# A change to a kernel

A Trainium2 kernel in Tile. Each change is traced through the code before it is run; then its result is given, and at the end why.

## The inputs

From the reference program:

~~~python
kernel_name = 'mk_conv_preact_d2_conv_nchw128_7b6f99'
~~~

The reference program's inputs, by name, type and shape:

~~~text
x: float32 [16, 128, 64, 64]
L0_conv_w_is: float32 [512, 128]
L0_conv_b_is: float32 [512]
L0_conv_w_ss: float32 [512, 128, 2]
L0_conv_b_ss: float32 [512]
L1_conv_pre_w: float32 [4, 128]
L1_conv_pre_b: float32 [4]
L1_conv_q_weights: float32 [2, 4, 3]
L1_conv_post_w: float32 [128, 4]
L1_conv_post_b: float32 [128]
~~~

## The kernel

This version passes the check below.

~~~python
import math
from contextlib import ExitStack
import numpy as np
import concourse.bass as bass
import concourse.tile as tile
from concourse import mybir
from concourse.masks import make_identity
from concourse._compat import with_exitstack
F32 = mybir.dt.float32
AF = mybir.ActivationFunctionType
ALU = mybir.AluOpType
PSUM = bass.MemoryType.PSUM
P = 128
NB = 16
NH = 64
NW = 64
SLOTS = 32
PAIRS = SLOTS // 2
NC = PAIRS * NB
RING = 40
ROWS = 4
BLOCK = ROWS * NW
LEAST = 128
AHEAD = RING - SLOTS
BAND = NW + 1
NSTEP = BAND + NW + SLOTS - 1
EPS = 1e-5
ROUND = 12582912.0
TWO_PI = float(np.nextafter(np.float32(2.0 * math.pi), np.float32(0.0)))
GO, GF, GI, GG = 0, 1, 2, 3
FUNC = {GO: AF.Sigmoid, GF: AF.Sigmoid, GI: AF.Sigmoid, GG: AF.Tanh}
ORDER = (GF, GI, GG, GO)
def constants():
    group = np.kron(np.eye(32), np.full((4, 4), 0.25))
    signs = [(1, 1 - 2 * (s >> 2 & 1), 1 - 2 * (s >> 1 & 1), 1 - 2 * (s & 1)) for s in range(8)]
    bits = np.array([[i >> (3 - w) & 1 for w in range(4)] for i in range(16)])
    expand = np.zeros((16, 16))
    angle = np.zeros((4, 16))
    shift = np.zeros((16, 1))
    for s, sg in enumerate(signs):
        for j in range(16):
            n = int(np.dot(sg, bits[j])) % 4
            expand[2 * s, j] = (1, 0, -1, 0)[n] / 8
            expand[2 * s + 1, j] = (0, 1, 0, -1)[n] / 8
        angle[:, 2 * s] = angle[:, 2 * s + 1] = np.array(sg) / 4
        shift[2 * s] = 0.25
    mask = np.kron(np.eye(8), np.ones((16, 1)))
    src = np.arange(16)
    for w in range(4):
        c, t = 8 >> w, 8 >> ((w + 2) % 4)
        src = np.array([src[i ^ t] if i & c else src[i] for i in range(16)])
    sign = np.zeros((4, 16))
    for i in range(16):
        sign[:, src[i]] = 1 - 2 * bits[i]
    wide = np.concatenate([group, np.tile(expand, (8, 1)), mask, np.tile(shift, (8, 1))], axis=1)
    four = np.concatenate([angle, np.tile(angle, (1, 8)), np.tile(sign, (1, 8))], axis=1)
    return wide.astype(np.float32), four.astype(np.float32)
@with_exitstack
def kernel_body(
    ctx: ExitStack,
    tc: tile.TileContext,
    x: bass.AP,
    w_is: bass.AP,
    b_is: bass.AP,
    w_ss: bass.AP,
    b_ss: bass.AP,
    pre_w: bass.AP,
    pre_b: bass.AP,
    q_weights: bass.AP,
    post_w: bass.AP,
    post_b: bass.AP,
    wide: bass.AP,
    four: bass.AP,
    out: bass.AP,
):
    nc = tc.nc
    xv = x.rearrange("b c h w -> b c (h w)")
    ov = out.rearrange("b c h w -> b c (h w)")
    const = ctx.enter_context(tc.tile_pool(name="const", bufs=1))
    dram = ctx.enter_context(tc.tile_pool(name="dram", bufs=1, space=bass.MemoryType.DRAM))
    ring = const.tile([P, RING // ROWS, NB, BLOCK], F32, name="ring")
    NLOW = NH - RING
    low = dram.tile([NB, P, NLOW * NW], F32, name="low")
    wide_sb = const.tile([P, 153], F32, name="wide_sb")
    group = wide_sb[:, 0:128]
    expand = wide_sb[:, 128:144]
    mask = wide_sb[:, 144:152]
    shift = wide_sb[:, 152:153]
    mean1 = const.tile([P, NB], F32, name="mean1")
    rstd1 = const.tile([P, NB], F32, name="rstd1")
    mean2 = const.tile([P, NB], F32, name="mean2")
    rstd2 = const.tile([P, NB], F32, name="rstd2")
    NG2 = NH // 4
    stats = const.tile([P, NB, NG2, 6], F32, name="stats")
    w_theta = const.tile([P, 128], F32, name="w_theta")
    w_image = const.tile([P, NB, 48], F32, name="w_image")
    b_image = const.tile([P, NB], F32, name="b_image")
    b_theta = const.tile([P, 1], F32, name="b_theta")
    w_amp = const.tile([P, 2, 128], F32, name="w_amp")
    w_out = const.tile([P, 128], F32, name="w_out")
    b_out = const.tile([P, 1], F32, name="b_out")
    def block(r):
        return (r + AHEAD if r < SLOTS else r - SLOTS) // ROWS
    def finish_stats(pool, psum, stats, mean, rstd, which):
        mv = pool.tile([P, NB, 2], F32, name=f"mv{which}", tag="gn_mv")
        for b in range(NB):
            nc.vector.bn_aggr(mv[:, b, :], stats[:, b].rearrange("p g s -> p (g s)"))
        ps = psum.tile([P, NB], F32, name=f"gm{which}", tag="small")
        nc.tensor.matmul(ps, lhsT=group, rhs=mv[:, :, 0], start=True, stop=True)
        nc.vector.tensor_copy(mean, ps)
        var = pool.tile([P, NB], F32, name=f"var{which}", tag="gn_var")
        nc.vector.tensor_sub(var, mv[:, :, 0], mean)
        nc.vector.tensor_mul(var, var, var)
        nc.vector.tensor_add(var, var, mv[:, :, 1])
        ps = psum.tile([P, NB], F32, name=f"gv{which}", tag="small")
        nc.tensor.matmul(ps, lhsT=group, rhs=var, start=True, stop=True)
        nc.vector.tensor_scalar_add(var, ps, EPS)
        sd = pool.tile([P, NB], F32, name=f"sd{which}", tag="gn_sd")
        nc.scalar.activation(sd, var, AF.Sqrt)
        r0 = pool.tile([P, NB], F32, name=f"r0{which}", tag="gn_r0")
        nc.vector.reciprocal(r0, sd)
        nc.vector.tensor_mul(sd, r0, r0)
        nc.vector.tensor_mul(sd, sd, var)
        nc.vector.tensor_scalar(sd, sd, -0.5, 1.5, ALU.mult, ALU.add)
        nc.vector.tensor_mul(rstd, r0, sd)
    with ExitStack() as scan:
        wpool = scan.enter_context(tc.tile_pool(name="wpool", bufs=1))
        wxT = wpool.tile([P, 512], F32, name="wxT")
        w0T = wpool.tile([P, 512], F32, name="w0T")
        w1T = wpool.tile([P, 512], F32, name="w1T")
        wsT = wpool.tile([P, 512], F32, name="wsT")
        bias = wpool.tile([P, 4], F32, name="bias")
        hinv = wpool.tile([P, NH], F32, name="hinv")
        cinv = wpool.tile([P, NH], F32, name="cinv")
        small = scan.enter_context(tc.tile_pool(name="small", bufs=2))
        ps_small = scan.enter_context(tc.tile_pool(name="ps_small", bufs=1, space=PSUM))
        def inv_step(j):
            ps = ps_small.tile([P, 4], F32, name=f"inv_ps{j}", tag="small")
            for g in range(4):
                nc.tensor.matmul(
                    ps[:, g : g + 1],
                    lhsT=wsT[:, g * 128 : (g + 1) * 128],
                    rhs=hinv[:, j : j + 1],
                    start=True,
                    stop=True,
                )
            yield
            gt = small.tile([P, 4], F32, name=f"inv_g{j}", tag="inv_g")
            nc.vector.tensor_add(gt, ps, bias)
            ac = small.tile([P, 4], F32, name=f"inv_a{j}", tag="inv_a")
            nc.scalar.activation(ac[:, 0:3], gt[:, 0:3], AF.Sigmoid)
            nc.scalar.activation(ac[:, 3:4], gt[:, 3:4], AF.Tanh)
            yield
            ig = small.tile([P, 1], F32, name=f"inv_i{j}", tag="inv_i")
            nc.vector.tensor_mul(ig, ac[:, GI : GI + 1], ac[:, GG : GG + 1])
            nc.vector.scalar_tensor_tensor(
                cinv[:, j + 1 : j + 2], cinv[:, j : j + 1], ac[:, GF : GF + 1], ig, ALU.mult, ALU.add
            )
            th = small.tile([P, 1], F32, name=f"inv_t{j}", tag="inv_t")
            nc.scalar.activation(th, cinv[:, j + 1 : j + 2], AF.Tanh)
            yield
            nc.vector.tensor_mul(hinv[:, j + 1 : j + 2], th, ac[:, GO : GO + 1])
        with ExitStack() as prep:
            pp = prep.enter_context(tc.tile_pool(name="prep", bufs=1))
            rest_pool = prep.enter_context(tc.tile_pool(name="rest", bufs=2))
            ps_prep = prep.enter_context(tc.tile_pool(name="ps_prep", bufs=2, space=PSUM))
            wx_n = pp.tile([P, 4, P], F32, name="wx_n")
            ws_n = pp.tile([P, 4, 2 * P], F32, name="ws_n")
            nc.scalar.dma_start(out=wx_n, in_=w_is.rearrange("(g o) c -> o g c", o=P))
            nc.scalar.dma_start(out=ws_n, in_=w_ss.rearrange("(g o) c k -> o g (c k)", o=P))
            b0 = pp.tile([P, 4], F32, name="b0")
            b1 = pp.tile([P, 4], F32, name="b1")
            nc.scalar.dma_start(out=b0, in_=b_is.rearrange("(g o) -> o g", o=P))
            nc.scalar.dma_start(out=b1, in_=b_ss.rearrange("(g o) -> o g", o=P))
            nc.scalar.dma_start(out=wide_sb, in_=wide)
            four_sb = pp.tile([4, 272], F32, name="four_sb")
            nc.scalar.dma_start(out=four_sb, in_=four)
            qw = pp.tile([P, 24], F32, name="qw")
            nc.scalar.dma_start(
                out=qw, in_=q_weights.rearrange("l w a -> (l w a)").partition_broadcast(P)
            )
            prew = pp.tile([4, P], F32, name="prew")
            preb = pp.tile([4, 1], F32, name="preb")
            postT = pp.tile([4, P], F32, name="postT")
            nc.scalar.dma_start(out=prew, in_=pre_w)
            nc.scalar.dma_start(out=preb, in_=pre_b.rearrange("(w one) -> w one", one=1))
            nc.scalar.dma_start(out=postT, in_=post_w.rearrange("o w -> w o"))
            nc.scalar.dma_start(out=b_out, in_=post_b.rearrange("(o one) -> o one", one=1))
            ident = pp.tile([P, P], F32, name="ident")
            make_identity(nc, ident)
            for g in range(4):
                for n, (dst, src) in enumerate(
                    ((wxT, wx_n[:, g, :]), (w0T, ws_n[:, g, 0::2]), (w1T, ws_n[:, g, 1::2]))
                ):
                    tp = ps_prep.tile([P, P], F32, name=f"tp{g}_{n}", tag="tp")
                    nc.tensor.transpose(tp, src, ident)
                    nc.scalar.copy(dst[:, g * 128 : (g + 1) * 128], tp)
            nc.vector.tensor_add(wsT, w0T, w1T)
            nc.vector.tensor_add(bias, b0, b1)
            nc.vector.memset(hinv[:, 0:1], 0.0)
            nc.vector.memset(cinv[:, 0:1], 0.0)
            q3 = qw.rearrange("p (n a) -> p a n", a=3)
            ang = pp.tile([P, 2, 3, 8], F32, name="ang")
            nc.vector.tensor_add(ang[:, 1, 0, :], q3[:, 0, :], q3[:, 2, :])
            nc.vector.tensor_sub(ang[:, 1, 1, :], q3[:, 0, :], q3[:, 2, :])
            nc.vector.tensor_copy(ang[:, 1, 2, :], q3[:, 1, :])
            nc.vector.tensor_scalar(
                ang[:, 0], ang[:, 1], 1.0 / (4.0 * math.pi), 0.25, ALU.mult, ALU.add
            )
            nc.vector.tensor_scalar_mul(ang[:, 1], ang[:, 1], 1.0 / (4.0 * math.pi))
            rnd = pp.tile([P, 2, 3, 8], F32, name="rnd")
            nc.vector.tensor_scalar(rnd, ang, ROUND, ROUND, ALU.add, ALU.subtract)
            nc.vector.tensor_sub(ang, ang, rnd)
            trig = pp.tile([P, 2, 3, 8], F32, name="trig")
            nc.scalar.activation(trig, ang, AF.Sin, scale=TWO_PI)
            co = pp.tile([P, 8, 8], F32, name="co")
            nc.vector.tensor_mul(co[:, 0], trig[:, 0, 0, :], trig[:, 0, 2, :])
            nc.vector.tensor_mul(co[:, 1], trig[:, 1, 0, :], trig[:, 0, 2, :])
            nc.vector.tensor_mul(co[:, 2], trig[:, 0, 1, :], trig[:, 1, 2, :])
            nc.vector.tensor_mul(co[:, 3], trig[:, 1, 1, :], trig[:, 1, 2, :])
            nc.vector.tensor_scalar_mul(co[:, 4:8], co[:, 0:4], -1.0)
            tp = ps_prep.tile([P, 16], F32, name="wt_ps", tag="tp")
            nc.tensor.matmul(tp, lhsT=prew, rhs=four_sb[:, 0:16], start=True, stop=True)
            nc.gpsimd.memset(w_image, 0.0)
            for j in range(8):
                nc.scalar.copy(w_theta[:, 16 * j : 16 * j + 16], tp)
            tp = ps_prep.tile([P, 1], F32, name="bt_ps", tag="tp")
            nc.tensor.matmul(tp, lhsT=four_sb[:, 16:144], rhs=preb, start=True, stop=True)
            nc.vector.tensor_add(b_theta, tp, shift)
            tp = ps_prep.tile([P, P], F32, name="wo_ps", tag="tp")
            nc.tensor.matmul(tp, lhsT=four_sb[:, 144:272], rhs=postT, start=True, stop=True)
            nc.scalar.copy(w_out, tp)
            cur = pp.tile([P, 2, 16], F32, name="amp_in")
            nc.vector.tensor_copy(cur[:, 0], expand)
            nc.vector.memset(cur[:, 1], 0.0)
            def rotate(s, l, w):
                d = pp.tile([P, 2, 16], F32, name=f"amp{l}{w}", tag=f"amp{w % 2}")
                n = 4 * l + w
                A, B, D, E, _nA, nB, nD, nE = (co[:, i, n : n + 1] for i in range(8))
                sv = s.rearrange("p c (h q l) -> p c h q l", q=2, l=8 >> w)
                dv = d.rearrange("p c (h q l) -> p c h q l", q=2, l=8 >> w)
                sm = s.rearrange("p c (h q l) -> p (c h) q l", q=2, l=8 >> w)
                dm = d.rearrange("p c (h q l) -> p (c h) q l", q=2, l=8 >> w)
                nc.vector.tensor_scalar_mul(d, s, A)
                def add(to, by, of):
                    nc.vector.scalar_tensor_tensor(to, of, by, to, ALU.mult, ALU.add)
                add(dm[:, :, 0], nD, sm[:, :, 1])
                add(dm[:, :, 1], D, sm[:, :, 0])
                for q in range(2):
                    add(dv[:, 0, :, q], (B, nB)[q], sv[:, 1, :, q])
                    add(dv[:, 1, :, q], (nB, B)[q], sv[:, 0, :, q])
                    add(dv[:, 0, :, q], E, sv[:, 1, :, 1 - q])
                    add(dv[:, 1, :, q], nE, sv[:, 0, :, 1 - q])
                return d
            def cnot(s, c, t):
                d = pp.tile([P, 2, 16], F32, name=f"cnot{c}", tag=f"amp{c % 2}")
                for ri in range(2):
                    sv = s[:, ri].rearrange("p (a b c d) -> p a b c d", a=2, b=2, c=2)
                    dv = d[:, ri].rearrange("p (a b c d) -> p a b c d", a=2, b=2, c=2)
                    def at(v, cv, tv):
                        k = [slice(None)] * 5
                        k[1 + c] = cv
                        if tv is not None:
                            k[1 + t] = tv
                        return v[tuple(k)]
                    nc.vector.tensor_copy(at(dv, 0, None), at(sv, 0, None))
                    nc.vector.tensor_copy(at(dv, 1, 0), at(sv, 1, 1))
                    nc.vector.tensor_copy(at(dv, 1, 1), at(sv, 1, 0))
                return d
            def circuit(cur):
                for w in range(4):
                    cur = rotate(cur, 0, w)
                    yield
                for w in range(4):
                    cur = cnot(cur, w, (w + 1) % 4)
                    yield
                for w in range(4):
                    cur = rotate(cur, 1, w)
                    yield
                flat = cur.rearrange("p c a -> p (c a)")
                for g in range(8):
                    nc.vector.tensor_scalar_mul(
                        w_amp[:, g // 4, 32 * (g % 4) : 32 * (g % 4) + 32], flat, mask[:, g : g + 1]
                    )
                yield
            steps = circuit(cur)
            for b in range(NB):
                n = SLOTS * NW
                for k0, k1, at in ((AHEAD // ROWS, RING // ROWS, 0), (0, AHEAD // ROWS, n)):
                    nc.sync.dma_start(
                        out=ring[:, k0:k1, b, :],
                        in_=xv[b, :, at : at + (k1 - k0) * BLOCK].rearrange("c (k n) -> c k n", n=BLOCK),
                    )
                rest = rest_pool.tile([P, NLOW * NW], F32, name=f"rest{b}", tag="rest")
                nc.sync.dma_start(out=rest, in_=xv[b, :, RING * NW :])
                for k in range(RING // ROWS):
                    nc.vector.bn_stats(stats[:, b, k, :], ring[:, k, b, :])
                for k in range(NLOW // ROWS):
                    nc.vector.bn_stats(
                        stats[:, b, RING // ROWS + k, :], rest[:, k * BLOCK : (k + 1) * BLOCK]
                    )
                for j in (2 * b, 2 * b + 1):
                    for _ in inv_step(j):
                        pass
                next(steps, None)
            finish_stats(pp, ps_small, stats, mean1, rstd1, 1)
        work = scan.enter_context(tc.tile_pool(name="work", bufs=1))
        ps_gate = scan.enter_context(tc.tile_pool(name="ps_gate", bufs=7, space=PSUM))
        hst = [work.tile([P, 2, NC], F32, name=f"hst{i}") for i in range(2)]
        cst = work.tile([P, 2, NC], F32, name="cst")
        xns = [work.tile([P, 2, NC], F32, name=f"xn{i}") for i in range(2)]
        dst = [work.tile([P, 2, NC], F32, name=f"diff{i}") for i in range(2)]
        edge = work.tile([P, NW, NB], F32, name="edge")
        none = work.tile([P, NB], F32, name="none")
        nc.gpsimd.memset(none, 0.0)
        for v in (*hst, cst, *xns, *dst):
            nc.gpsimd.memset(v, 0.0)
        origin = ring[:, 0, 0, 0:1]
        def active(t):
            return max(0, t - BAND - NW + 1), min(t + 1, SLOTS)
        def columns(t):
            lo, hi = active(t)
            return lo // 2 * NB, (hi + 1) // 2 * NB
        def wide(t):
            a, b = columns(t)
            a, b = max(0, min(a, b - LEAST)), max(b, min(NC, a + LEAST))
            return a, b
        def diagonal(t, band, q, j0, j1):
            j = j0
            while j < j1:
                odd = (j + AHEAD // 2 * (1 - band)) % 2
                n = 1 if odd or j + 1 == j1 else (j1 - j) // 2 * 2
                r = 2 * j + q + AHEAD * (1 - band)
                at = r // ROWS * NB * BLOCK + r % ROWS * NW + t - BAND * band - 2 * j - q
                dims = [[BLOCK, NB]]
                if n > 1:
                    dims = [[NB * BLOCK - ROWS, n // 2], [2 * NW - 2, 2]] + dims
                yield j, n, bass.AP(origin.tensor, origin.offset + at, [list(origin.ap[0])] + dims)
                j += n
        def slots(t, band):
            return max(0, t - BAND * band - NW + 1), min(SLOTS, t - BAND * band + 1)
        def over(v, n):
            if n == 1:
                return v
            return v.unsqueeze(1).unsqueeze(1).to_broadcast([P, n // 2, 2, NB])
        def by_pairs(v, q, j, n):
            v = v[:, q, j * NB : (j + n) * NB]
            return v if n == 1 else v.rearrange("p (k h i) -> p k h i", h=2, i=NB)
        def normalised(t):
            xn = xns[t % 2]
            for band in range(2):
                s0, s1 = slots(t, band)
                j0, j1 = max(0, s0 - 1 + s0 % 2) // 2, (s1 + 1) // 2
                for j, n, x0 in diagonal(t, band, 0, j0, j1):
                    nc.gpsimd.tensor_sub(by_pairs(xn, 0, j, n), x0, over(mean1, n))
                j0, j1 = s0 // 2, s1 // 2
                uppers = diagonal(t, band, 0, j0, j1)
                for (j, n, lower), (_, _, upper) in zip(diagonal(t, band, 1, j0, j1), uppers):
                    nc.gpsimd.tensor_sub(by_pairs(xn, 1, j, n), lower, upper)
            a, b = columns(t)
            v = xn[:, :, a:b].rearrange("p q (j i) -> p q j i", i=NB)
            n = (b - a) // NB
            r = rstd1.unsqueeze(1).unsqueeze(1).to_broadcast([P, 2, n, NB])
            nc.gpsimd.tensor_mul(v, v, r)
        def gate_ps(t):
            a, b = wide(t)
            ps = {}
            for g in ORDER:
                ps[g] = ps_gate.tile([P, 2, NC], F32, name=f"ps{t}_{g}", tag="gate")
                nc.tensor.matmul(
                    ps[g][:, :, a:b],
                    lhsT=wxT[:, g * 128 : (g + 1) * 128],
                    rhs=xns[t % 2][:, :, a:b],
                    start=True,
                    stop=True,
                )
            return ps
        def one_slot(v, s):
            j = s // 2 * NB
            return v[:, s % 2, j : j + NB]
        def begin(copy, v, s, of, r):
            copy(one_slot(v, s), of[:, r : r + 1].to_broadcast([P, NB]))
        def differences(t, now, diff):
            a, b = columns(t)
            nc.vector.tensor_sub(diff[:, 1, a:b], now[:, 1, a:b], now[:, 0, a:b])
            if a == 0:
                above = edge[:, t - BAND, :] if BAND <= t < BAND + NW else none
                nc.gpsimd.tensor_sub(diff[:, 0, 0:NB], above, now[:, 0, 0:NB])
            a1 = max(a, NB)
            if a1 < b:
                nc.gpsimd.tensor_sub(diff[:, 0, a1:b], now[:, 1, a1 - NB : b - NB], now[:, 0, a1:b])
        def residual(t, new):
            for band in range(2):
                s0, s1 = slots(t, band)
                for q in range(2):
                    j0, j1 = (s0 + 1 - q) // 2, (s1 + 1 - q) // 2
                    for j, n, x1 in diagonal(t, band, q, j0, j1):
                        nc.gpsimd.tensor_add(x1, x1, by_pairs(new, q, j, n))
            for g in range(NG2):
                if t == 4 * g + 3 + (NW - 1 if 4 * g < SLOTS else BAND + NW - 1 - SLOTS):
                    waiting.extend((g, i) for i in range(NB))
                    if 4 * g < NLOW:
                        nc.sync.dma_start(
                            out=low[:, :, 4 * g * NW : (4 * g + 4) * NW].rearrange("b c n -> c b n"),
                            in_=ring[:, block(4 * g)],
                        )
        def statistics(n):
            for _ in range(min(len(waiting), n)):
                g, i = waiting.pop(0)
                q = block(4 * g)
                nc.vector.bn_stats(stats[:, i, g, :], ring[:, q, i, :])
                if i == NB - 1 and 4 * g < NLOW:
                    nc.sync.dma_start(
                        out=ring[:, q],
                        in_=xv[:, :, (RING + 4 * g) * NW : (RING + 4 * g + 4) * NW].rearrange(
                            "b c n -> c b n"
                        ),
                    )
        def step(t, ps):
            a, b = columns(t)
            a0, b0 = wide(t)
            now, new, diff = hst[t % 2], hst[(t + 1) % 2], dst[t % 2]
            inv = inv_step(SLOTS + t) if t < NH - 1 - SLOTS else iter(())
            def product(g, half, w, rhs):
                nc.tensor.matmul(
                    ps[g][:, half, a0:b0],
                    lhsT=w[:, g * 128 : (g + 1) * 128],
                    rhs=rhs[:, a0:b0],
                    start=False,
                    stop=True,
                    skip_group_check=True,
                )
            def add(g):
                v = ps[g][:, 1, a:b]
                nc.vector.tensor_add(v, v, both[g][:, a:b])
            def activate(g):
                to = act[GG] if g == GG else ps[g]
                nc.scalar.activation(
                    to[:, :, a:b], ps[g][:, :, a:b], FUNC[g], bias=bias[:, g : g + 1]
                )
            differences(t, now, diff)
            for g in ORDER:
                product(g, 0, wsT, now[:, 0])
            next(inv, None)
            statistics(6)
            if t:
                residual(t - 1, now)
            if t + 2 < NSTEP:
                normalised(t + 2)
            both = {}
            for g in ORDER:
                both[g] = work.tile([P, NC], F32, name=f"both{t}_{g}", tag=f"both{g}")
                nc.scalar.copy(both[g][:, a:b], ps[g][:, 0, a:b])
            act = {g: ps[g] for g in ORDER}
            act[GG] = work.tile([P, 2, NC], F32, name=f"g{t}", tag="g")
            for g in (GF, GI):
                product(g, 1, w1T, diff[:, 1])
            for g in (GF, GI):
                product(g, 0, w0T, diff[:, 0])
            for g in (GG, GO):
                product(g, 1, w1T, diff[:, 1])
                product(g, 0, w0T, diff[:, 0])
            add(GF)
            activate(GF)
            add(GI)
            activate(GI)
            next(inv, None)
            add(GG)
            activate(GG)
            c = cst[:, :, a:b]
            nc.vector.tensor_mul(c, c, act[GF][:, :, a:b])
            add(GO)
            activate(GO)
            next(inv, None)
            later = gate_ps(t + 1) if t + 1 < NSTEP else None
            ig = act[GI][:, :, a:b]
            nc.vector.tensor_mul(ig, ig, act[GG][:, :, a:b])
            th = act[GG]
            for q in range(2):
                nc.vector.tensor_add(c[:, q], c[:, q], ig[:, q])
                nc.scalar.activation(th[:, q, a:b], c[:, q], AF.Tanh)
            fresh = [
                (s, SLOTS * band + s)
                for band in range(2)
                for s in [t + 1 - BAND * band]
                if 0 <= s < SLOTS
            ]
            for q in range(2):
                nc.vector.tensor_mul(new[:, q, a:b], th[:, q, a:b], act[GO][:, q, a:b])
                for s, r in fresh:
                    if s % 2 == q:
                        begin(nc.vector.tensor_copy, new, s, hinv, r)
                        begin(nc.scalar.copy, cst, s, cinv, r)
            next(inv, None)
            if SLOTS - 1 <= t < SLOTS - 1 + NW:
                nc.gpsimd.tensor_copy(edge[:, t - SLOTS + 1, :], one_slot(new, SLOTS - 1))
            return later
        waiting = []
        begin(nc.gpsimd.tensor_copy, hst[0], 0, hinv, 0)
        begin(nc.gpsimd.tensor_copy, cst, 0, cinv, 0)
        with tc.manual_schedule():
            normalised(0)
            normalised(1)
            ps = gate_ps(0)
            for t in range(NSTEP):
                ps = step(t, ps)
            residual(NSTEP - 1, hst[NSTEP % 2])
        for g, i in waiting:
            nc.vector.bn_stats(stats[:, i, g, :], ring[:, block(4 * g), i, :])
        finish_stats(small, ps_small, stats, mean2, rstd2, 2)
        nc.vector.tensor_mul(
            w_image[:, :, 16:32],
            w_theta[:, 0:16].unsqueeze(1).to_broadcast([P, NB, 16]),
            rstd2.unsqueeze(2).to_broadcast([P, NB, 16]),
        )
        mr = small.tile([P, NB], F32, name="mr", tag="gn_var")
        nc.vector.tensor_mul(mr, mean2, rstd2)
        ps = ps_small.tile([P, NB], F32, name="mr_ps", tag="small")
        nc.tensor.matmul(ps, lhsT=w_theta, rhs=mr, start=True, stop=True)
        nc.vector.tensor_sub(b_image, b_theta.to_broadcast([P, NB]), ps)
    lowp = ctx.enter_context(tc.tile_pool(name="lowp", bufs=2))
    trp = ctx.enter_context(tc.tile_pool(name="trp", bufs=2))
    ps_t = ctx.enter_context(tc.tile_pool(name="ps_t", bufs=2, space=PSUM))
    ps_a = ctx.enter_context(tc.tile_pool(name="ps_a", bufs=1, space=PSUM))
    ps_o = ctx.enter_context(tc.tile_pool(name="ps_o", bufs=1, space=PSUM))
    def image(b):
        lt = lowp.tile([P, NLOW * NW], F32, name=f"low{b}", tag="low")
        nc.sync.dma_start(out=lt, in_=low[b])
        at = [lt[:, 512 * k : 512 * k + 512] for k in range(NLOW // 8)]
        for k in range(NLOW // 8, 8):
            q = block(8 * k)
            at.append(ring[:, q : q + 2, b, :])
        return lt, at
    def angles(b, at):
        th = ps_t.tile([P, 512], F32, name=f"theta{b}", tag="theta")
        for h in range(2):
            for j in range(4):
                nc.tensor.matmul(
                    th[32 * j : 32 * j + 32, :],
                    lhsT=w_image[:, b, 16 - 16 * h : 48 - 16 * h],
                    rhs=at[2 * j + h],
                    start=(h == 0),
                    stop=(h == 1),
                    tile_position=(0, 32 * j),
                )
        y = trp.tile([P, 512], F32, name=f"y{b}", tag="y")
        nc.scalar.activation(y, th, AF.Identity, bias=b_image[:, b : b + 1])
        r = trp.tile([P, 512], F32, name=f"r{b}", tag="r")
        nc.vector.tensor_scalar(r, y, ROUND, ROUND, ALU.add, ALU.subtract)
        nc.vector.tensor_sub(y, y, r)
        tr = trp.tile([P, 512], F32, name=f"tr{b}", tag="tr")
        nc.scalar.activation(tr, y, AF.Sin, scale=TWO_PI)
        return tr
    def squares(b, tr):
        sq = []
        for h in range(2):
            am = ps_a.tile([P, 512], F32, name=f"am{b}_{h}", tag=f"am{h}")
            nc.tensor.matmul(am, lhsT=w_amp[:, h, :], rhs=tr, start=True, stop=True)
            s = trp.tile([P, 512], F32, name=f"sq{b}_{h}", tag=f"sq{h}")
            nc.scalar.activation(s, am, AF.Square)
            sq.append(s)
        return sq
    def finish(b, lt, at, sq):
        for h in range(2):
            po = [ps_o.tile([P, 512], F32, name=f"po{b}_{h}_{j}", tag=f"po{j}") for j in range(4)]
            for j in range(4):
                k = 32 * j
                nc.tensor.matmul(
                    po[j],
                    lhsT=w_out[k : k + 32, :],
                    rhs=sq[h][k : k + 32, :],
                    start=True,
                    stop=True,
                    tile_position=(k, 0),
                )
            for j in range(4):
                x1 = at[4 * h + j]
                y = po[j]
                if len(x1.shape) == 3:
                    y = y.rearrange("p (k n) -> p k n", n=BLOCK)
                nc.vector.scalar_tensor_tensor(x1, y, b_out, x1, ALU.add, ALU.add)
        nc.sync.dma_start(out=ov[b, :, 0 : NLOW * NW], in_=lt)
        for r0, r1 in ((NLOW, SLOTS), (SLOTS, NH)):
            q = block(r0)
            nc.sync.dma_start(
                out=ov[b, :, r0 * NW : r1 * NW].rearrange("c (k n) -> c k n", n=BLOCK),
                in_=ring[:, q : q + (r1 - r0) // ROWS, b, :],
            )
    before = None
    for b in range(NB):
        lt, at = image(b)
        tr = angles(b, at)
        if before is not None:
            finish(*before)
        before = (b, lt, at, squares(b, tr))
    finish(*before)
_INS = [
    "x",
    "L0_conv_w_is",
    "L0_conv_b_is",
    "L0_conv_w_ss",
    "L0_conv_b_ss",
    "L1_conv_pre_w",
    "L1_conv_pre_b",
    "L1_conv_q_weights",
    "L1_conv_post_w",
    "L1_conv_post_b",
]
def kernel(**inputs):
    import concourse.bacc as _bacc
    from concourse.bass_utils import run_bass_kernel_spmd as _run
    nc = _bacc.Bacc("TRN2", target_bir_lowering=False, num_devices=1)
    arrays, args = {}, []
    wide, four = constants()
    given = [(name, np.ascontiguousarray(inputs[name])) for name in _INS]
    for name, a in given + [("wide", wide), ("four", four)]:
        arrays[f"in_{name}_dram"] = a
        args.append(
            nc.dram_tensor(
                f"in_{name}_dram", a.shape, mybir.dt.from_np(a.dtype), kind="ExternalInput"
            ).ap()
        )
    args.append(nc.dram_tensor("out_0_dram", (NB, P, NH, NW), F32, kind="ExternalOutput").ap())
    with tile.TileContext(nc) as tc:
        kernel_body(tc, *args)
    r = _run(nc, [arrays], core_ids=[0])
    return r.results[0]["out_0_dram"]
~~~

## The check

Each version is built for the chip and then run in the instruction-level simulator with its race detector on. The run must end, and the outputs must be finite and agree with the reference within bounds. A version can fail by a data race, a semaphore race, a deadlock, NaN or inf, wrong values, a read of memory that it has not written, or a refusal by the build. The simulator fills memory that was never written with NaN and refuses most reads of bytes that still belong to an earlier tile. Tile gives a tile its slot at its first write; tiles of one tag take their slots in the order in which the code first writes them, while other ready work may be reordered; a deadlock over slots is found when the kernel is built. The race detector takes semaphore waits and drains, with what follows from them, as order. Queue order serves between TensorE's matmuls and transposes, except in the row-tile case below; on another engine it does not order a compute instruction's write after an earlier compute instruction's read, whatever the distance. It also counts as data races, when nothing orders them, two engines on one PSUM bank and 32-partition quadrant, reads included; two matmuls from different row tiles of one tiling mode into one bank and quadrant; and two Pool instructions in which different Q7 cores both read or both write the same 16 partitions, the cores being counted from each operand's start partition. A wait on an engine's compute instruction covers its earlier compute instructions. Most reads of SBUF or PSUM bytes last written under another tensor's name are refused, padding included.

## Change 1, to the kernel above

~~~diff
--- before.py
+++ after.py
@@ -20,6 +20,8 @@
 RING = 40
 ROWS = 4
 BLOCK = ROWS * NW
+CHUNK = 2 * BLOCK
+EARLY = 24
 LEAST = 128
 AHEAD = RING - SLOTS
 BAND = NW + 1
@@ -101,10 +103,9 @@
     b_out = const.tile([P, 1], F32, name="b_out")
     def block(r):
         return (r + AHEAD if r < SLOTS else r - SLOTS) // ROWS
-    def finish_stats(pool, psum, stats, mean, rstd, which):
-        mv = pool.tile([P, NB, 2], F32, name=f"mv{which}", tag="gn_mv")
-        for b in range(NB):
-            nc.vector.bn_aggr(mv[:, b, :], stats[:, b].rearrange("p g s -> p (g s)"))
+    def channel_stats(mv, b, n):
+        nc.vector.bn_aggr(mv[:, b, :], stats[:, b, 0:n].rearrange("p g s -> p (g s)"))
+    def finish_stats(pool, psum, mv, mean, rstd, which):
         ps = psum.tile([P, NB], F32, name=f"gm{which}", tag="small")
         nc.tensor.matmul(ps, lhsT=group, rhs=mv[:, :, 0], start=True, stop=True)
         nc.vector.tensor_copy(mean, ps)
@@ -133,6 +134,7 @@
         hinv = wpool.tile([P, NH], F32, name="hinv")
         cinv = wpool.tile([P, NH], F32, name="cinv")
         small = scan.enter_context(tc.tile_pool(name="small", bufs=2))
+        gates = scan.enter_context(tc.tile_pool(name="gates", bufs=1))
         ps_small = scan.enter_context(tc.tile_pool(name="ps_small", bufs=1, space=PSUM))
         def inv_step(j):
             ps = ps_small.tile([P, 4], F32, name=f"inv_ps{j}", tag="small")
@@ -145,24 +147,23 @@
                     stop=True,
                 )
             yield
-            gt = small.tile([P, 4], F32, name=f"inv_g{j}", tag="inv_g")
-            nc.vector.tensor_add(gt, ps, bias)
             ac = small.tile([P, 4], F32, name=f"inv_a{j}", tag="inv_a")
-            nc.scalar.activation(ac[:, 0:3], gt[:, 0:3], AF.Sigmoid)
-            nc.scalar.activation(ac[:, 3:4], gt[:, 3:4], AF.Tanh)
+            for g in ORDER:
+                nc.scalar.activation(
+                    ac[:, g : g + 1], ps[:, g : g + 1], FUNC[g], bias=bias[:, g : g + 1]
+                )
             yield
-            ig = small.tile([P, 1], F32, name=f"inv_i{j}", tag="inv_i")
-            nc.vector.tensor_mul(ig, ac[:, GI : GI + 1], ac[:, GG : GG + 1])
-            nc.vector.scalar_tensor_tensor(
-                cinv[:, j + 1 : j + 2], cinv[:, j : j + 1], ac[:, GF : GF + 1], ig, ALU.mult, ALU.add
-            )
+            ig = small.tile([P, 2], F32, name=f"inv_i{j}", tag="inv_i")
+            nc.gpsimd.tensor_mul(ig[:, 0:1], ac[:, GF : GF + 1], cinv[:, j : j + 1])
+            nc.gpsimd.tensor_mul(ig[:, 1:2], ac[:, GI : GI + 1], ac[:, GG : GG + 1])
+            nc.gpsimd.tensor_add(cinv[:, j + 1 : j + 2], ig[:, 0:1], ig[:, 1:2])
             th = small.tile([P, 1], F32, name=f"inv_t{j}", tag="inv_t")
             nc.scalar.activation(th, cinv[:, j + 1 : j + 2], AF.Tanh)
             yield
-            nc.vector.tensor_mul(hinv[:, j + 1 : j + 2], th, ac[:, GO : GO + 1])
+            nc.gpsimd.tensor_mul(hinv[:, j + 1 : j + 2], th, ac[:, GO : GO + 1])
         with ExitStack() as prep:
             pp = prep.enter_context(tc.tile_pool(name="prep", bufs=1))
-            rest_pool = prep.enter_context(tc.tile_pool(name="rest", bufs=2))
+            rest_pool = prep.enter_context(tc.tile_pool(name="rest", bufs=6))
             ps_prep = prep.enter_context(tc.tile_pool(name="ps_prep", bufs=2, space=PSUM))
             wx_n = pp.tile([P, 4, P], F32, name="wx_n")
             ws_n = pp.tile([P, 4, 2 * P], F32, name="ws_n")
@@ -213,7 +214,7 @@
             nc.vector.tensor_sub(ang, ang, rnd)
             trig = pp.tile([P, 2, 3, 8], F32, name="trig")
             nc.scalar.activation(trig, ang, AF.Sin, scale=TWO_PI)
-            co = pp.tile([P, 8, 8], F32, name="co")
+            co = gates.tile([P, 8, 8], F32, name="co")
             nc.vector.tensor_mul(co[:, 0], trig[:, 0, 0, :], trig[:, 0, 2, :])
             nc.vector.tensor_mul(co[:, 1], trig[:, 1, 0, :], trig[:, 0, 2, :])
             nc.vector.tensor_mul(co[:, 2], trig[:, 0, 1, :], trig[:, 1, 2, :])
@@ -230,11 +231,11 @@
             tp = ps_prep.tile([P, P], F32, name="wo_ps", tag="tp")
             nc.tensor.matmul(tp, lhsT=four_sb[:, 144:272], rhs=postT, start=True, stop=True)
             nc.scalar.copy(w_out, tp)
-            cur = pp.tile([P, 2, 16], F32, name="amp_in")
+            cur = gates.tile([P, 2, 16], F32, name="amp_in")
             nc.vector.tensor_copy(cur[:, 0], expand)
             nc.vector.memset(cur[:, 1], 0.0)
             def rotate(s, l, w):
-                d = pp.tile([P, 2, 16], F32, name=f"amp{l}{w}", tag=f"amp{w % 2}")
+                d = gates.tile([P, 2, 16], F32, name=f"amp{l}{w}", tag=f"amp{w % 2}")
                 n = 4 * l + w
                 A, B, D, E, _nA, nB, nD, nE = (co[:, i, n : n + 1] for i in range(8))
                 sv = s.rearrange("p c (h q l) -> p c h q l", q=2, l=8 >> w)
@@ -253,7 +254,7 @@
                     add(dv[:, 1, :, q], nE, sv[:, 0, :, 1 - q])
                 return d
             def cnot(s, c, t):
-                d = pp.tile([P, 2, 16], F32, name=f"cnot{c}", tag=f"amp{c % 2}")
+                d = gates.tile([P, 2, 16], F32, name=f"cnot{c}", tag=f"amp{c % 2}")
                 for ri in range(2):
                     sv = s[:, ri].rearrange("p (a b c d) -> p a b c d", a=2, b=2, c=2)
                     dv = d[:, ri].rearrange("p (a b c d) -> p a b c d", a=2, b=2, c=2)
@@ -284,6 +285,8 @@
                     )
                 yield
             steps = circuit(cur)
+            mv1 = pp.tile([P, NB, 2], F32, name="mv1")
+            done = 0
             for b in range(NB):
                 n = SLOTS * NW
                 for k0, k1, at in ((AHEAD // ROWS, RING // ROWS, 0), (0, AHEAD // ROWS, n)):
@@ -291,19 +294,19 @@
                         out=ring[:, k0:k1, b, :],
                         in_=xv[b, :, at : at + (k1 - k0) * BLOCK].rearrange("c (k n) -> c k n", n=BLOCK),
                     )
-                rest = rest_pool.tile([P, NLOW * NW], F32, name=f"rest{b}", tag="rest")
-                nc.sync.dma_start(out=rest, in_=xv[b, :, RING * NW :])
-                for k in range(RING // ROWS):
-                    nc.vector.bn_stats(stats[:, b, k, :], ring[:, k, b, :])
-                for k in range(NLOW // ROWS):
-                    nc.vector.bn_stats(
-                        stats[:, b, RING // ROWS + k, :], rest[:, k * BLOCK : (k + 1) * BLOCK]
-                    )
-                for j in (2 * b, 2 * b + 1):
-                    for _ in inv_step(j):
+                of = [ring[:, k : k + 2, b, :] for k in range(0, RING // ROWS, 2)]
+                for k in range(RING * NW, NH * NW, CHUNK):
+                    rest = rest_pool.tile([P, CHUNK], F32, name=f"rest{b}_{k}", tag="rest")
+                    nc.sync.dma_start(out=rest, in_=xv[b, :, k : k + CHUNK])
+                    of.append(rest)
+                for k, v in enumerate(of):
+                    nc.vector.bn_stats(stats[:, b, k, :], v)
+                channel_stats(mv1, b, len(of))
+                while done * NB < EARLY * (b + 1):
+                    for _ in inv_step(done):
                         pass
-                next(steps, None)
-            finish_stats(pp, ps_small, stats, mean1, rstd1, 1)
+                    done += 1
+            finish_stats(pp, ps_small, mv1, mean1, rstd1, 1)
         work = scan.enter_context(tc.tile_pool(name="work", bufs=1))
         ps_gate = scan.enter_context(tc.tile_pool(name="ps_gate", bufs=7, space=PSUM))
         hst = [work.tile([P, 2, NC], F32, name=f"hst{i}") for i in range(2)]
@@ -420,7 +423,7 @@
             a, b = columns(t)
             a0, b0 = wide(t)
             now, new, diff = hst[t % 2], hst[(t + 1) % 2], dst[t % 2]
-            inv = inv_step(SLOTS + t) if t < NH - 1 - SLOTS else iter(())
+            inv = inv_step(EARLY + t) if t < NH - 1 - EARLY else iter(())
             def product(g, half, w, rhs):
                 nc.tensor.matmul(
                     ps[g][:, half, a0:b0],
@@ -442,6 +445,8 @@
             for g in ORDER:
                 product(g, 0, wsT, now[:, 0])
             next(inv, None)
+            if t > SLOTS:
+                next(steps, None)
             statistics(6)
             if t:
                 residual(t - 1, now)
@@ -464,7 +469,6 @@
             activate(GF)
             add(GI)
             activate(GI)
-            next(inv, None)
             add(GG)
             activate(GG)
             c = cst[:, :, a:b]
@@ -507,7 +511,10 @@
             residual(NSTEP - 1, hst[NSTEP % 2])
         for g, i in waiting:
             nc.vector.bn_stats(stats[:, i, g, :], ring[:, block(4 * g), i, :])
-        finish_stats(small, ps_small, stats, mean2, rstd2, 2)
+        mv2 = small.tile([P, NB, 2], F32, name="mv2")
+        for b in range(NB):
+            channel_stats(mv2, b, NG2)
+        finish_stats(small, ps_small, mv2, mean2, rstd2, 2)
         nc.vector.tensor_mul(
             w_image[:, :, 16:32],
             w_theta[:, 0:16].unsqueeze(1).to_broadcast([P, NB, 16]),
@@ -518,14 +525,14 @@
         ps = ps_small.tile([P, NB], F32, name="mr_ps", tag="small")
         nc.tensor.matmul(ps, lhsT=w_theta, rhs=mr, start=True, stop=True)
         nc.vector.tensor_sub(b_image, b_theta.to_broadcast([P, NB]), ps)
-    lowp = ctx.enter_context(tc.tile_pool(name="lowp", bufs=2))
+    lowp = ctx.enter_context(tc.tile_pool(name="lowp", bufs=3))
     trp = ctx.enter_context(tc.tile_pool(name="trp", bufs=2))
     ps_t = ctx.enter_context(tc.tile_pool(name="ps_t", bufs=2, space=PSUM))
     ps_a = ctx.enter_context(tc.tile_pool(name="ps_a", bufs=1, space=PSUM))
     ps_o = ctx.enter_context(tc.tile_pool(name="ps_o", bufs=1, space=PSUM))
     def image(b):
         lt = lowp.tile([P, NLOW * NW], F32, name=f"low{b}", tag="low")
-        nc.sync.dma_start(out=lt, in_=low[b])
+        nc.gpsimd.dma_start(out=lt, in_=low[b])
         at = [lt[:, 512 * k : 512 * k + 512] for k in range(NLOW // 8)]
         for k in range(NLOW // 8, 8):
             q = block(8 * k)
@@ -534,7 +541,7 @@
     def angles(b, at):
         th = ps_t.tile([P, 512], F32, name=f"theta{b}", tag="theta")
         for h in range(2):
-            for j in range(4):
+            for j in (2, 3, 1, 0):
                 nc.tensor.matmul(
                     th[32 * j : 32 * j + 32, :],
                     lhsT=w_image[:, b, 16 - 16 * h : 48 - 16 * h],
@@ -548,9 +555,8 @@
         r = trp.tile([P, 512], F32, name=f"r{b}", tag="r")
         nc.vector.tensor_scalar(r, y, ROUND, ROUND, ALU.add, ALU.subtract)
         nc.vector.tensor_sub(y, y, r)
-        tr = trp.tile([P, 512], F32, name=f"tr{b}", tag="tr")
-        nc.scalar.activation(tr, y, AF.Sin, scale=TWO_PI)
-        return tr
+        nc.scalar.activation(y, y, AF.Sin, scale=TWO_PI)
+        return y
     def squares(b, tr):
         sq = []
         for h in range(2):
~~~

### Trace

1. The hunks, in order.
- `CHUNK = 512` and `EARLY = 24` are added.
- `bn_aggr` moves into `channel_stats`, and `finish_stats` takes `mv`.
- A `gates` pool (bufs=1) is opened in `scan`.
- `inv_step` loses `inv_g`, reads the `small` PSUM bank from ScalarE, widens `inv_i` to two columns, and moves its products to Pool.
- `rest` goes to 6 slots.
- `co`, `amp_in`, `amp*` and `cnot*` move from `pp` to `gates`.
- `mv1` appears; the prep loop uses 512-wide `bn_stats` and runs only `EARLY` inverse steps.
- `step` starts `inv_step(EARLY + t)`, advances `steps` when `t > SLOTS`, and drops one `next(inv, None)`.
- `mv2` appears after the scan.
- `lowp` goes to 3 slots, and the `low[b]` load moves to the Pool queue.
- `angles` reorders its column tiles and takes Sin in place in `y`.

2. Statistics in prep. `of` holds five views `ring[:, k : k + 2, b, :]` (k = 0, 2, 4, 6, 8), each [128, 2, 256], so 512 values. Then k runs 2560, 3072, 3584 for three `rest` chunks of 512. That makes eight groups of equal count covering 40 + 24 rows. `channel_stats(mv1, b, 8)` reads `stats[:, b, 0:8]`, and all eight are written just before. The second use passes `NG2` = 16 groups of 256, written by `statistics` and the tail loop. No group is read unwritten.

3. Are the `rest` slots safe? They take 6 × 2048 = 12288 bytes, where two tiles of 6144 stood, so the total is the same. Each tile is written by a DMA and read by one `bn_stats`, and the slot release follows that read.

4. SBUF during the scan, in bytes padded to 32.
- const: 163840 + 640 + 256 + 6144 + 512 + 3072 + 64 + 32 + 1024 + 512 + 32 = 176128.
- wpool: 8192 + 32 + 256 + 256 = 8736.
- gates: 256 + 128 + 128 + 128 = 640.
- small: (32 × 3 + 64 × 3 + 128) × 2 = 832.
- work: 4096 × 4 for hst, xn, diff and edge, plus 2048 for cst, 64, 4096 for both, and 2048 for g, giving 24640.
- The sum is 210976, against the about 208 KiB that the Trainium skill's SBUF page leaves usable.
- The image phase has 176128 + lowp 18432 + trp (y, r, sq0, sq1) 16384 = 210944. Both phases fit.

5. Does the circuit outlive its operands? `rotate` reads `co` and `cur`, now in `gates`, which stays open through the scan. `mask` is in `const`. The generator yields 4 + 4 + 4 + 1 = 13 times. It is advanced at t = 33 to 45, and NSTEP = 65 + 64 + 31 = 160, so `w_amp` is filled before `squares`. `prep` has closed by then, but nothing of `pp` is touched in it.

6. Are the new Pool operands legal? `ig`, `ac`, `cinv`, `th` and `hinv` are all SBUF. The only PSUM read in `inv_step` is `nc.scalar.activation(ac[:, g : g + 1], ps[:, g : g + 1], ...)`, which ScalarE may make. All Pool operands span 128 partitions from 0, so each core stays on its own 16 partitions.

7. The prep inverse steps. `while done * NB < EARLY * (b + 1)`: at b = 0, done 0 and 1 satisfy 0 < 24 and 16 < 24, giving two steps. At b = 1, 32 < 48 gives one, and done is 3. At b = 15 the bound is 384 = 24 × 16, so done ends at 24. Steps j = 0 to 23 run to exhaustion by `for _ in inv_step(done)`, including the last `tensor_mul`. So `hinv` and `cinv` columns 0 to 24 are written.

8. The scan inverse steps. `inv_step` still has three `yield` lines: after the matmuls, after the gate activations, and after `nc.scalar.activation(th, ...)`. That is four segments, and the fourth is `nc.gpsimd.tensor_mul(hinv[:, j + 1 : j + 2], th, ac[:, GO : GO + 1])`. Four `next` calls are needed to reach its end.

9. How many calls remain in `step`? One stands after the `wsT` products, one after `activate(GO)`, and one after the `fresh` loop. The one after `activate(GI)` is removed. Three remain. Call 1 runs the matmuls, call 2 the four activations, and call 3 `ig`, `cinv` and `th`, stopping at the third `yield`. The generator is then dropped; closing it at a `yield` runs no further statement.

10. Does anything else advance it? `next(steps, None)` advances `circuit`, not `inv`. `inv` is local to `step` and is rebound each trip. So the fourth segment is never issued in the scan.

11. Real columns. At t = 0, j = 24: the matmul reads `hinv[:, 24:25]`, which is written; `cinv[:, 25]` is written; `hinv[:, 25]` is not. At t = 1, j = 25: `rhs=hinv[:, j : j + 1]` reads column 25. Who writes it? `memset(hinv[:, 0:1], 0.0)` covers column 0 and prep covers 1 to 24. No line writes column 25 to 63. The matmul at t = 1 therefore reads SBUF bytes that were never written. A middle trip, t = 20, reads column 44, and the last, t = 38, reads column 62; both are equally unwritten.

12. Could those bytes hold finite values from another tile? `wpool` is opened after `const` and before `prep`, and nothing released earlier lies beneath it. The fill is NaN, so `inv_ps25` would be NaN, then `ac` and `cinv[:, 26]`. Independently, `begin(nc.vector.tensor_copy, new, s, hinv, r)` with r = t + 1 reads column 25 at t = 24 and would put NaN into `hst`.

13. The remaining places.
- The order `(2, 3, 1, 0)` keeps each column tile in its own 32 output partitions, and `start=(h == 0)` still leads in each quadrant. The Trainium skill's PSUM page makes the zero region per bank and quadrant, so the groups do not clear each other.
- `nc.scalar.activation(y, y, AF.Sin, ...)` is elementwise in place, with no later use of the old value.
- The load of `low[b]` on the Pool queue depends on the tracked stores to the `low` tile.

14. Weighing. The space sums, the moved pools and the tile order hold. The lost fourth resumption is fixed by program text on every schedule. It is met at the second scan step, before any output exists. The forecast is a read of never-written memory in `hinv[:, 25]`, with NaN as its consequence if the read is let through.

Verdict before the run: it reads memory that it has not written, or goes out of bounds (chance of passing: 3 in 100).

### Result

The version read memory that it had not written, or went out of bounds.

~~~text
RuntimeError: Attempt to read data for sbuf tensor hinv_83 (id: 25) accessed memory that's uninitialized
~~~

## Trying a fix

Steps 8 to 11 found it: `hinv` in the message is the tensor whose column 25 the t = 1 matmul reads, because three `next(inv, None)` calls never reach segment four. A repair can supply a fourth call; the deleted one, after `activate(GI)`, keeps all four segments spread.

~~~diff
--- before.py
+++ after.py
@@ -470,4 +470,5 @@
             add(GI)
             activate(GI)
+            next(inv, None)
             add(GG)
             activate(GG)
~~~

With four calls per trip, t = 0 writes `hinv[:, 25]` before t = 1 reads it, and t = 38 writes column 63. Columns 0 to 24 come from prep. No tile is added, so the total of 210976 bytes stands, and the call sits where the passing kernel had it. The remaining risk is in later code that the stopped run never reached: the circuit inside the scan, and the Pool load of `low[b]`. Both look ordered. Chance of passing: 92 in 100.

The patched version passed the check.

The run passed, which confirms that the fourth call closes the fault; the patched version was not run on a chip. It cures the fault, since columns 25 to 63 of `hinv` are now computed. It gives up one line of the change, the removed call, and keeps the rest. A fourth call is not the only repair: dropping the `yield` after the gate activations would leave three segments for the three calls. That version was not run. The Pool load and the circuit's late start passed with the whole, but no run tested either alone.

## Why change 1 failed

A generator with three `yield` lines, each executed once, needs four resumptions to run its last segment; a Python generator that is dropped at a `yield` issues nothing more. The rule comes from the code's own count. Before the change, `step` held four `next(inv, None)` calls, one for each segment. On a chip (not run) the missing products would also have done harm: `begin` would copy columns that nothing computed into the hidden state.

The trace in hindsight. The forecast was right, and steps 8 to 11 decided it. The space sums of step 4, the circuit count of step 5 and the column-tile order of step 13 also hold. Step 12's NaN chain was not reached, because the simulator refused the read itself. The patched version differs from the failing one in the restored call alone, so its pass settles for the simulator the doubts about space, `gates`, the circuit's late start and the tile order. The trace named no second fault, and none appeared.

To carry over. When a change alters the `next` calls on a generator that emits instructions, or its yields, count the yields that it executes (a `yield` in a loop counts once for each pass) against the calls that it gets before it is dropped. The segment after the last `yield` needs one call more than there are yields, and later code may read what it writes.
